# A change to a kernel

A Trainium2 kernel in raw Bass. Each change is traced through the code before it is run; then its result is given, and at the end why.

## The inputs

From the reference program:

~~~python
kernel_name = 'mk_lm_tower_d1_tok_ids512_r4_9efc51'
~~~

The reference program's inputs, by name, type and shape:

~~~text
x: int32 [32, 128]
itok_BS_0_21: int32 [32, 128]
L0_tok_W_embed: float32 [22, 128]
L0_tok_W_proj: float32 [128, 128]
L0_tok_b_proj: float32 [128]
L0_tok_W_gap: float32 [256]
L0_tok_b_gap: float32 [1]
L0_attn_Wq: float32 [8, 16]
L0_attn_Wk: float32 [8, 16]
L0_attn_Wv: float32 [8, 16, 16]
L0_attn_Wm: float32 [128, 128]
L0_ffn_Wg: float32 [128, 8]
L0_ffn_W: float32 [8, 128, 512]
L0_ffn_V: float32 [8, 128, 512]
L0_ffn_W2: float32 [8, 512, 128]
~~~

## The kernel

This version passes the check below. Parts that the changes do not touch are left out, as marked.

~~~python
import concourse.bass as bass
from concourse import mybir
from contextlib import ExitStack
def tower(nc, tok_x, tok_y, we_t, w_proj, b_proj, w_gap, b_gap, iota66, wqk_pl, wv_bd, w_m, w_g, w_up, v_up, w_down,
          eye, below, head_mask, row_consts, rank8, region0, out):
    f32 = mybir.dt.float32
    i32 = mybir.dt.int32
    ALU = mybir.AluOpType
    ACT = mybir.ActivationFunctionType
    AX = mybir.AxisListType
    NB, T, E = 32, 128, 128
    NV = we_t.shape[1]
    H = T // 2
    ROWS = 26
    BLKS = 5
    STEPS = ROWS * BLKS
    SKEW = 2
# ... lines 18 to 20 left out
    RT = BLKS * PITCH
    RING = 3 * ROWS
# ... lines 23 to 29 left out
    with ctx:
        def sb(name, shape, dt=f32):
            return ctx.enter_context(nc.sbuf_tensor(name, shape, dt))
        def pb(name, shape, dt=f32):
            return ctx.enter_context(nc.psum_tensor(name, shape, dt))
        def sem(name):
            return ctx.enter_context(nc.semaphore(name))
        th_dram = nc.dram_tensor("th_dram", (2, NB, T, T), f32).ap()
        g_dram = nc.dram_tensor("g_dram", (2, NB, T, T), f32).ap()
        x_dram = nc.dram_tensor("x_dram", (2, NB, T, T), f32).ap()
# ... lines 40 to 43 left out
        NQ = NB // 4
        TILES = 2 * NB * T // 128 + NX - 1
        HALF = NB // 2
        EARLY = 2 * HALF * T // 128 - NX + 1
# ... lines 48 to 82 left out
        run = sb("run", [128, NQ + 1, NX])
# ... lines 84 to 91 left out
        D = al("D", [128, 6 * H + 2 * RT * (H + 1) + (STEPS + RING + 3 * ROWS) * H])
        at, parts = 0, []
        for shape in ((2, 2, H), (2, H), (RT, H + 1), (RT, H + 1), (STEPS, H), (RING, H), (ROWS, 3, H)):
# ... lines 95 to 97 left out
            part = D[:, at:at + size]
            at += size
            parts.append(part.rearrange("p (a b c) -> p a b c", b=shape[1], c=shape[2]) if len(shape) == 3
                         else part.rearrange("p (a c) -> p a c", c=shape[1]))
        U, V, M, X, TH, N, C3 = parts
        free = D[:, at - (RING + 3 * ROWS) * H:at]
        tokx = TH[0:V3, SKEW:SKEW + NB * T // H, :].rearrange("p a c -> p (a c)").bitcast(i32)
# ... lines 105 to 107 left out
        ye = al("ye", [128, H + 2], i32)
        te = al("te", [128, H + 2])
# ... lines 110 to 120 left out
        gm = al("gm", [NV, NV])
        gpart = al("gpart", [NV, 3, NV], bf16)
        gleft = al("gleft", [NV, 2, NV])
        uv = al("uv", [NV, 2])
        cnt = al("cnt", [NV, 2, 4, NB])
        thr = al("thr", [T, NB, T])
        align.close()
        wup_hi, wup_lo, vup_hi, vup_lo = (
            sb(n, [128, NX, F], fr) for n in ("wup_hi", "wup_lo", "vup_hi", "vup_lo"))
        wdn = sb("wdn", [128, NX, FC, E])
        def parts_of(c):
            kind, e = c // NX, c % NX
            staged = stage[c % 2][:]
# ... lines 134 to 140 stand in the diff
        x1 = [sb(f"x1{k}", [T, 4, T]) for k in range(2)]
        xn = [sb(f"xn{k}", [T, 4, T]) for k in range(2)]
        xnt = [sb(f"xnt{k}", [128, 512]) for k in range(2)]
        rden = sb("rden", [128, T])
        heads_sb = sb("heads_sb", [128, 4, T])
        ybuf = sb("ybuf", [T, YR, T])
        ont = [sb(f"ont{k}", [128, 5 * T]) for k in range(2)]
        x3t = sb("x3t", [128, 512])
        sq = [sb(f"sq{k}", [128, 1024]) for k in range(3)]
        pt = [sb(f"pt{k}", [128, 1024]) for k in range(2)]
        qk_hi = sb("qk_hi", [128, 128], fr)
        qk_x = sb("qk_x", [128, 128])
        qk_k = sb("qk_k", [128, 128])
# ... lines 154 to 170 left out
        first = sb("first", [128, 4])
# ... lines 172 to 174 left out
        slot = sb("slot", [128, NQ, 2, 4], i32)
        tilesf = sb("tilesf", [128, TILES])
        tilf = sb("tilf", [128, 2, TILES])
        past = sb("past", [128, TILES, NX])
        ones8 = sb("ones8", [128, NX])
        xrow = [stage[k // 2][:, ROW * (k % 2):ROW * (k % 2) + ROW] for k in range(4)]
        yrow = [ybuf[:, k, :] for k in range(YR)]
        xcol_hi = [sb(f"xcol_hi{k}", [128, T], fr)[:, :] for k in range(2)]
        xcol_lo = [sb(f"xcol_lo{k}", [128, T], fr)[:, :] for k in range(2)]
        act_up = [sq[0][:, F * k:F * k + F] for k in range(2)]
        hid = [sq[1][:, F * k:F * k + F] for k in range(2)]
        hidt = xnt
        dest = sb("dest", [128, YR], i32)
        rowgate = sb("rowgate", [128, YR])
        ya = [sq[q // 2][:, 512 * (q % 2):512 * (q % 2) + 512].rearrange("p (b j) -> p b j", j=T)
# ... lines 190 to 196 stand in the diff
        s_cnt = sem("s_cnt")
        s_small = sem("s_small")
        s_smallv = sem("s_smallv")
        s_gyp = sem("s_gyp")
        s_gy = sem("s_gy")
        s_thp = sem("s_thp")
        s_thf = sem("s_thf")
        s_thr = sem("s_thr")
        s_th = [sem(f"s_th{c}") for c in range(BLKS)]
        s_gap = sem("s_gap")
        s_edge = sem("s_edge")
        s_init = sem("s_init")
# ... lines 209 to 212 left out
        s_lin = sem("s_lin")
# ... lines 214 to 216 left out
        s_lst = [sem(f"s_lst{c}") for c in range(BLKS)]
# ... lines 218 to 221 left out
        s_e2 = sem("s_e2")
        s_out = sem("s_out")
        s_ohy = sem("s_ohy")
        s_tokx = sem("s_tokx")
        s_thw = [sem(f"s_thw{c}") for c in range(BLKS)]
        s_qkh = sem("s_qkh")
        s_stage = [sem(f"s_stage{k}") for k in range(2)]
        s_whi = sem("s_whi")
        s_wlo = sem("s_wlo")
        s_wd = sem("s_wd")
        s_wraw = sem("s_wraw")
        s_sent = sem("s_sent")
        s_rkc = sem("s_rkc")
# ... lines 235 to 241 stand in the diff
        s_dv = sem("s_dv")
        s_xn = sem("s_xn")
        s_var = sem("s_var")
        s_lnv = sem("s_lnv")
        s_root = sem("s_root")
        s_hs = sem("s_hs")
        s_hx = sem("s_hx")
        s_xntp = sem("s_xntp")
        s_xnt = sem("s_xnt")
        s_va = sem("s_va")
        s_qkp = sem("s_qkp")
        s_qk = sem("s_qk")
# ... lines 254 to 271 left out
        s_x3t = sem("s_x3t")
# ... lines 273 to 295 left out
        s_yl = [sem(f"s_yl{q}") for q in range(NQ)]
# ... lines 297 to 299 left out
        def need(eng, s, n):
            if n > 0:
                eng.wait_ge(s, n)
        def shifted(t, row, rows, second):
            a = t[:, row:row + rows, 0:H]
            return bass.AP(tensor=a.tensor, offset=a.offset, ap=[a.ap[0], [H + 1, rows], [1, second], [1, H]])
        def cells(t, s, lo, hi):
            return t[:, s, lo:hi]
        def span(c, h):
            lo, hi = max(c * ROWS, SKEW * h), min((c + 1) * ROWS, T + SKEW * h)
            return lo, hi
        def lane_rows(t, d, h, lo, hi):
            lo, hi = lo - SKEW * h, hi - SKEW * h
            a = t[d, :, lo:hi, :] if d == 0 else t[d, :, T - hi:T - lo, :][:, ::-1, :]
            return a[:, :, H * h:H * h + H]
        def slot_of(i, r):
            return i * PITCH + r
        def above(k):
            return ps[:, 7, H * (k % 2):H * (k % 2) + H]
        def weights_of(s):
            bank = 1 + s % 6
            return ps[:, bank, 0:3 * H].rearrange("p (a c) -> p a c", c=H)
# ... lines 322 to 329 left out
        for i in range(BLKS):
# ... lines 331 to 333 left out
            for e in range(ROWS + LAG):
                edges += 1
                of_m, of_x = edge_rows(e)
                if of_m:
                    m_edge[i, of_m + SKEW] = edges
                if of_x:
                    x_edge[i, of_x + SKEW] = edges
# ... lines 341 to 344 left out
        def quad(piece, n, ahead):
            if (n + ahead) % 4 == 0 and 0 <= n + ahead < NB:
                piece((n + ahead) // 4)
        def late(piece, n, ahead, by):
            q = (n + ahead) // 4
            if (n + ahead) % 4 == 0 and 0 <= q < NQ - 3:
                piece(q)
            q = (n + ahead + by) // 4
            if (n + ahead + by) % 4 == 0 and NQ - 3 <= q < NQ:
                piece(q)
        def pta(n):
            return n + (n + 1) // 2
        def ptd(n):
            return n // 2
        def at_tile(k):
            return slice(k, k + 1) if isinstance(k, int) else bass.ds(k, 1)
        def round_of(k, c):
            return 16 * (k // 4 + 1) if isinstance(k, int) else (k - c) * 4 + 16
        def sent_rows(k, w):
            return 16 * (k // YR + 1) if isinstance(k, int) else k - w + 16
        def over(a, n):
# ... lines 366 to 371 stand in the diff
                                                < min(span(BLKS - 1, h)[1], (BLKS - 1) * ROWS + b)
                                                for a, b in zip(LAST, LAST[1:]) for h in range(2))]
        @block.sync
        def _(sp):
            sp.dma_start(toky[:], tok_y.partition_broadcast(NV)).then_inc(s_tok, 16)
            sp.dma_start(tokx[:], tok_x.partition_broadcast(V3)).then_inc(s_tokx, 16)
            sp.wait_ge(s_thf, NQ)
            sp.wait_ge(s_thr, NQ)
            for c in range(BLKS):
                lo, hi = c * ROWS, min((c + 1) * ROWS, T)
                sp.dma_start(th_dram[0][:, lo:hi, :].rearrange("b i j -> i b j"), thf[lo:hi, :, :]).then_inc(s_thw[c], 16)
                sp.dma_start(th_dram[1][:, T - hi:T - lo, :].rearrange("b i j -> i b j"),
                             thr[T - hi:T - lo, :, :]).then_inc(s_thw[c], 16)
                sp.wait_ge(s_thw[c], 32)
                sp.wait_ge(s_cnt, 2)
                for h in range(2):
                    lo, hi = span(c, h)
                    for d in range(2):
# ... lines 390 to 423 stand in the diff
                sp.dma_start(xf[:], x_dram[0, b].rearrange("b i j -> i b j")).then_inc(s_ldx, 16)
                sp.dma_start(xb[:], x_dram[1, b].rearrange("b i j -> i b j")).then_inc(s_ldx, 16)
            def load_weights(c):
                kind, e = c // NX, c % NX
                need(sp, s_whi, c - 1)
                need(sp, s_wlo, c - 1)
                sp.dma_start(stage[c % 2][:], (w_up, v_up)[kind][e]).then_inc(s_stage[c % 2], 16)
# ... lines 431 to 438 stand in the diff
                    load_down(n - CHUNKS)
            sp.wait_ge(s_pad0, 2)
            sp.dma_start(xd_dram[NX * REG:NX * REG + 128, :], padt[:]).then_inc(s_padw, 16)
            sp.wait_ge(s_whi, CHUNKS)
            sp.wait_ge(s_wlo, CHUNKS)
            def pad(e):
                sp.wait_ge(s_counts, 1)
                row = sp.value_load(tili[0:1, 2, e:e + 1], min_val=0, max_val=NX * REG)
                sp.dma_start(xd_dram[bass.ds(row, 128), :], padt[:]).then_inc(s_padw, 16)
            def rows_sent(quads, tables):
                for k in range(8):
                    sp.wait_ge(s_sc[k], 16 * quads)
# ... lines 451 to 459 left out
            for k in range(UNROLLED):
                if k == EARLY:
                    rows_sent(NQ, 2)
# ... lines 463 to 473 left out
            for q in range(NQ):
                b = slice(4 * q, 4 * q + 4)
# ... lines 476 to 478 left out
            for q in range(NQ):
                b = slice(4 * q, 4 * q + 4)
                sp.wait_ge(s_fin, 2 * q + 2)
                sp.dma_start(out[b].rearrange("b i j -> i b j"), h1[:, b, :]).then_inc(s_out, 16)
            sp.wait_ge(s_out, 16 * NQ)
        @block.tensor
        def _(pe):
            def three(dst, a, b, first=True, last=True):
                nc.tensor.matmul(dst, a[0], b[0], start=first, stop=False)
# ... lines 488 to 496 left out
            for q in range(NQ):
# ... lines 498 to 500 left out
            for q in range(NQ):
# ... lines 502 to 506 left out
                m.then_inc(s_thp, 1)
            pe.wait_ge(s_cnt, 3)
            pe.wait_ge(s_thf, 1)
            pe.wait_ge(s_thr, 1)
            pe.wait_ge(s_const, 16 * 10)
            pe.wait_ge(s_thf, 2)
            pe.wait_ge(s_thr, 2)
            nc.tensor.matmul(ps[:, 1, 0:E], raw_v[:], raw_m[:], start=True, stop=True)
            nc.tensor.matmul(ps[:, 0, 0:1], cnt[:, 0].rearrange("p r b -> p (r b)"), uv[:, 0:1], start=True, stop=False)
            nc.tensor.matmul(ps[:, 0, 0:1], cnt[:, 1].rearrange("p r b -> p (r b)"), uv[:, 1:2],
                             start=False, stop=True).then_inc(s_small, 1)
            pe.wait_ge(s_zd, 1)
            pe.wait_ge(s_gap, 1)
# ... lines 520 to 526 stand in the diff
            def project(q):
# ... lines 528 to 533 stand in the diff
                m.then_inc(s_qkp, 1)
            def distances(n):
                q, k = n // 4, n % 4
                g = slice(32 * k, 32 * k + 32)
                pe.wait_ge(s_kx, q + 1)
                need(pe, s_sq, n)
                for c in range(2):
                    m = nc.tensor.matmul(ps[:, 3 + c, :], qs[q % 2][g, :], kx[q % 2][g, 512 * c:512 * c + 512],
                                         start=True, stop=True)
                m.then_inc(s_d, 1)
            def turn_and_attend(n):
                turned = n - 1
                q, k = turned // 4, turned % 4
# ... lines 547 to 563 left out
                if n > 0:
                    for h in [*range(0, NH, 2), *range(1, NH, 2)]:
                        bank, at = (1, 0) if k == 3 else (7, T + T * k)
                        nc.tensor.matmul(ps[16 * (h - h % 2):16 * (h - h % 2) + 32, bank, at:at + T],
# ... lines 568 to 572 left out
                                             start=False, stop=(k == 3 and h % 2 == 1))
                    m.then_inc(s_o, 1)
            def spread(q):
                pe.wait_ge(s_rden, q + 1)
                pe.wait_ge(s_num, 2 * q + 2)
                for k in range(4):
                    m = nc.tensor.matmul(ps[:, 1, T * k:T * k + T], heads_sb[:, k, :], rden[:], start=True, stop=True)
                m.then_inc(s_bc, 1)
            def merge(q):
                pe.wait_ge(s_on, q + 1)
                for k in range(4):
                    c = slice(T * k, T * k + T)
                    m = nc.tensor.matmul(ps[:, 1, c], ont[q % 2][:, T + T * k:2 * T + T * k], wm_sb[:], start=True, stop=True)
# ... lines 586 to 599 stand in the diff
                    m = nc.tensor.matmul(ps[:, 2, 256 + NX * k:256 + NX * k + NX], x3t[:, T * k:T * k + T], wg_sb[:],
                                         start=True, stop=True)
                m.then_inc(s_lgp, 1)
            def ranks(q):
                pe.wait_ge(s_msk, q + 1)
                nc.tensor.matmul(ps[:, 2, 320:320 + NX * 5], below_sb[:], msk[:, :, :].rearrange("p b e -> p (b e)"),
                                 start=True, stop=False)
                for j in range(4):
                    of_batch = msk[:, j, :]
                    m = nc.tensor.matmul(ps[:, 2, 320 + NX * (j + 1):320 + NX * 5], ones_sb[:],
                                         bass.AP(tensor=of_batch.tensor, offset=of_batch.offset,
                                                 ap=[of_batch.ap[0], [0, 4 - j], of_batch.ap[1]]), start=False, stop=(j == 3))
                m.then_inc(s_rkp, 1)
# ... lines 613 to 618 left out
            def up(k, c, e):
                pe.wait_ge(s_xc, k + 1)
                pe.wait_ge(s_xcl, k + 1)
                for n, hi, lo, free in ((3, wup_hi, wup_lo, s_silu), (4, vup_hi, vup_lo, s_hid)):
                    if not (isinstance(k, int) and k < 1):
                        pe.wait_ge(free, k)
                    m = three(ps[:, n, :], (xcol_hi[c % 2], xcol_lo[c % 2]),
                              [w[:, bass.ds(e, 1), :].rearrange("p e f -> p (e f)") for w in (hi, lo)])
# ... lines 627 to 644 left out
            def experts_begin():
# ... lines 646 to 650 left out
                pe.wait_ge(s_num, 2 * NQ)
# ... lines 652 to 654 left out
            def pe_tiles(first, count):
                places = range(count)
                expert = {0: expert_of(first)}
                for n in places:
                    k, c = first + n, n % 4
# ... lines 660 to 667 left out
                    if n + 1 < count and (not isinstance(k, int) or k + 1 < TILES):
                        expert[n + 1] = expert_of(k + 1)
                    if not isinstance(k, int) or k >= 2:
                        down(k - 2, (c + 2) % 4, expert[n - 2])
            pe.wait_ge(s_const, 16 * 10)
            pe.wait_ge(s_consts, 6)
            pe.wait_ge(s_wraw, 1)
            for n in STEPS_OF_ATTENTION:
                pair(distances, n, 2)
                if 0 <= n <= NB:
                    turn_and_attend(n)
                k = n - START
                if k >= 0:
# ... lines 681 to 692 stand in the diff
                if k >= 1:
                    turn(k - 1, (k + 3) % 4)
                if k >= 2:
                    down(k - 2, (k + 2) % 4, expert.pop(k - 2))
                late(ranks, n, -15, 1)
            pe.wait_ge(s_table, 2)
            with pe.Fori(UNROLLED, ROUNDS_END, 8) as t:
                pe_tiles(t, 8)
            pe_tiles(ROUNDS_END, TILES - ROUNDS_END + 2)
        @block.scalar
        def _(act):
            for dst, src in ((wet_sb[:], we_t), (wproj_sb[:], w_proj), (bproj_sb[:], b_proj),
                             (wgap_sb[:], w_gap), (bgap_sb[:], b_gap), (iota_sb[:], iota66)):
# ... lines 706 to 732 left out
            def to_right_half(i, e):
                of_m, of_x = edge_rows(e)
                if of_m is not None:
                    act.wait_ge(s_row, i * ROWS + of_m)
                    m, m_to = M[0:64, slot_of(i, of_m), H:H + 1], M[64:128, slot_of(i, of_m + SKEW), 0:1]
                if of_x is not None:
                    act.wait_ge(s_lin, i * ROWS + of_x)
                    x, x_to = X[0:64, slot_of(i, of_x), H:H + 1], X[64:128, slot_of(i, of_x + SKEW), 0:1]
                if of_m is not None and of_x is not None:
                    edge(beside(m_to, x_to), beside(m, x))
                elif of_m is not None:
                    edge(m_to, m)
                else:
                    edge(x_to, x)
            for i in range(BLKS):
                if i > 0:
                    act.wait_ge(s_ren, 4 * i)
                    first = slot_of(i, 0)
                    edge(beside(M[64:128, first + SKEW, 0:1], X[64:128, first + SKEW, 0:1]),
                         beside(M[0:64, first, H:H + 1], X[0:64, first, H:H + 1]))
                for e in range(ROWS + LAG):
# ... lines 754 to 759 stand in the diff
                act.wait_ge(s_var, k)
                nc.scalar.activation(lnv[:, c, 0:n, :], var[:, c, 0:n, :], ACT.Ln).then_inc(s_lnv, 1)
                act.wait_ge(s_lnv, k)
                nc.scalar.activation(r1[:, c, 0:n, :], lnv[:, c, 0:n, :], ACT.Exp, scale=-0.5).then_inc(s_root, 1)
            rounds = [0]
            def posterior(q):
                act.wait_ge(s_e2, q + 1)
                nc.scalar.activation(h0q[q % 2][:], h0q[q % 2][:], ACT.Exp).then_inc(s_half, 1)
            def root_first(q):
                rounds[0] += 1
                root(rounds[0], 0, 2)
            def root_second(q):
# ... lines 772 to 775 left out
            def tokens_high(q):
                act.wait_ge(s_xntp, q + 1)
                need(act, s_qkp, q - 1)
                nc.scalar.activation(xnt[q % 2][:], ps[:, 0, :], ACT.Copy).then_inc(s_xnt, 1)
# ... lines 780 to 788 left out
            def qk_high(q):
                act.wait_ge(s_qkp, q + 1)
                need(act, s_qk, q)
                nc.scalar.activation(qk_hi[:], ps[:, 2, 0:T], ACT.Copy).then_inc(s_qkh, 1)
# ... lines 793 to 814 left out
            def inputs(q):
                act.wait_ge(s_x3tp, q + 1)
                need(act, s_lgp, q)
                nc.scalar.activation(x3t[:], ps[:, 0, :], ACT.Copy).then_inc(s_x3t, 1)
            def gates(q):
                act.wait_ge(s_df, q + 1)
                if q < NQ - 3:
# ... lines 822 to 833 left out
                nc.scalar.activation(act_up[c % 2], ps[:, 3, :], ACT.Silu).then_inc(s_silu, 1)
            def hidden_turned(k, c):
                act.wait_ge(s_htp, k + 1)
                if not (isinstance(k, int) and k < 2):
                    act.wait_ge(s_dn, k - 1)
                nc.scalar.activation(hidt[c % 2][:], ps[:, 5, :], ACT.Copy).then_inc(s_ht, 1)
            def act_tile(k, c, head=False, tail=0):
                if tail < 2:
                    silu(k, c)
                if tail < 1:
                    columns(k + 1, (c + 1) % 4)
                if not (head and k < 1) and tail < 3:
# ... lines 846 to 860 stand in the diff
                    columns(0, 0)
                k = n - START
                if 0 <= k < UNROLLED:
                    act_tile(k, k % 4, head=True)
            with act.Fori(UNROLLED, ROUNDS_END, 4) as t:
                for c in range(4):
                    act_tile(t + c, c)
            for k in range(ROUNDS_END, TILES + 1):
                act_tile(k, k % 4, tail=max(0, k - TILES + 2))
        @block.gpsimd
        def _(pool):
            pool.memset(padt[:], 0.0).then_inc(s_pad0, 1)
# ... lines 873 to 877 left out
            pool.memset(M[:, :, 0:1], NEG)
            pool.memset(X[:, :, 0:1], X0)
            pool.memset(X[:, 0, 1:H + 1], X0)
# ... lines 881 to 885 left out
            pool.memset(M[0:64, 0, 1:H + 1], NEG)
            pool.memset(M[0:64, 0, 0:1], 0.0)
            pool.memset(TH[0:64, T:STEPS, :], 0.0).then_inc(s_init, 1)
            pool.wait_ge(s_init, 2)
            pool.memset(M[64:128, 0, 1:H + 1], 0.0)
            pool.memset(TH[64:128, 0, :], 0.0)
            pool.memset(TH[64:128, 1, :], -NEG).then_inc(s_init, 1)
            for i in range(BLKS):
                for k in range(ROWS):
                    s, at = i * ROWS + k, slot_of(i, k)
                    n = N[:, s % RING, :]
                    pool.wait_ge(s_add, i * ADDS + k + 1)
                    pool.tensor_tensor(C3[:, k, 0:2, :], shifted(M, at, 1, 2),
                                       bass.AP(tensor=n.tensor, offset=n.offset,
                                               ap=[n.ap[0], [H, 1], [0, 2], [1, H]]),
                                       ALU.subtract).then_inc(s_diff, 1)
                    pool.tensor_tensor(C3[:, k, 2, :], M[:, at + 1, 0:H], n, ALU.subtract).then_inc(s_diff, 1)
            for c in range(BLKS):
                pool.wait_ge(s_lst[c], stored[c])
# ... lines 905 to 920 left out
            def inputs_normed(q):
                pool.wait_ge(s_hs, q + 1)
                for k in range(4):
                    m = pool.tensor_scalar(h1[:, 4 * q + k, :], h0q[q % 2][:, k, :], hs[:, q % 2, 0, k:k + 1],
                                           hs[:, q % 2, 1, k:k + 1], ALU.mult, ALU.add)
                m.then_inc(s_hx, 1)
            def weights(c):
                hi, lo, staged = parts_of(c)
                pool.wait_ge(s_stage[c % 2], 16 * (c // 2 + 1))
                pool.tensor_copy(hi, staged).then_inc(s_whi, 1)
                pool.wait_ge(s_whi, c + 1)
                pool.tensor_tensor(lo, staged, hi.bitcast(f32), ALU.subtract).then_inc(s_wlo, 1)
            def keys_of_heads(q):
                pool.wait_ge(s_qk, q + 1)
# ... lines 935 to 938 left out
                pool.wait_ge(s_x3, q + 1)
                pool.tensor_copy(pay[q % 3][:, :, 1, 0:E], pay[q % 3][:, :, 0, 0:E]).then_inc(s_x3c, 1)
            def sent(q):
                if q + 3 >= NQ:
                    return
                for k in range(8):
                    pool.wait_ge(s_sc[k], 16 * q + 16)
                pool.engine_nop().then_inc(s_sent, 1)
            def scatter(k, w):
                pool.wait_ge(s_dest, k + 1)
                pool.wait_ge(s_y, k + 1)
                pool.nop(nofuse=True)
# ... lines 951 to 960 stand in the diff
                    weights(n + 1)
                if n >= SCATTERS_FROM:
                    scatter(n - SCATTERS_FROM, (n - SCATTERS_FROM) % YR)
            for k in range(START + UNROLLED - SCATTERS_FROM, UNROLLED):
                scatter(k, k % YR)
            with pool.Fori(UNROLLED, YROUNDS_END, YR) as t:
                for j in range(YR):
                    scatter(t + j, (UNROLLED + j) % YR)
            for k in range(YROUNDS_END, TILES):
                scatter(k, k % YR)
        @block.vector
        def _(dve):
# ... lines 973 to 994 left out
            V_.reduce_sum(cnt[:, 1, 0, :], ohy[:, :].rearrange("p (b i) -> p b i", i=T), AX.X).then_inc(s_cnt, 1)
# ... lines 996 to 1000 left out
            V_.reduce_sum(cnt[:, 0, 0, :], ohx[0:NV, :].rearrange("p (b i) -> p b i", i=T), AX.X).then_inc(s_cnt, 1)
# ... lines 1002 to 1014 left out
            def row(t, s):
                return cells(t, s, 1, H + 1)
            for i in range(BLKS):
                def best_from_above(k):
                    at = slot_of(i, k)
# ... lines 1020 to 1022 left out
                    nc.vector.scalar_tensor_tensor(above(k), cells(M, at, 0, H), n2a[:, 0:1], row(M, at),
                                                   ALU.add, ALU.max).then_inc(s_above, 1)
                def weigh(k):
                    at = slot_of(i, k)
                    need(dve, s_lin, i * ROWS + k)
# ... lines 1028 to 1030 left out
                    x = shifted(X, at, 1, 2)
                    x = bass.AP(tensor=x.tensor, offset=x.offset, ap=[x.ap[0], x.ap[2], x.ap[3]])
                    nc.vector.tensor_tensor(U[:, k % 2], x, weights_of(i * ROWS + k)[:, 0:2, :], ALU.mult).then_inc(s_weigh, 1)
                def best_of_row(k):
                    s, at = i * ROWS + k, slot_of(i, k + 1)
# ... lines 1036 to 1040 left out
                    nc.vector.tensor_tensor_scan(row(M, at), above(k), TH[:, s, :], cells(M, at, 0, 1),
                                                 ALU.max, ALU.subtract).then_inc(s_row, 1)
                def sums(of_n, of_v):
                    if of_n is not None:
                        s = i * ROWS + of_n
                        dve.wait_ge(s_row, s + 1)
                        if of_n == 0 and i > 2:
                            dve.wait_ge(s_lst[i - 3], stored[i - 3])
                        m, th, n = row(M, slot_of(i, of_n + 1)), TH[:, s, :], N[:, s % RING, :]
# ... lines 1050 to 1058 left out
                def sum_of_row(k):
                    at = slot_of(i, k + 1)
# ... lines 1061 to 1063 left out
                    nc.vector.tensor_tensor_scan(row(X, at), weights_of(i * ROWS + k)[:, 2, :], V[:, k % 2, :], cells(X, at, 0, 1),
                                                 ALU.mult, ALU.add).then_inc(s_lin, 1)
# ... lines 1066 to 1076 left out
                if i < BLKS - 1:
                    def from_row(t, r):
                        a = t[:, slot_of(i, ROWS) + r, :]
                        return bass.AP(tensor=a.tensor, offset=a.offset, ap=[a.ap[0], [1, H + 2]])
                    dve.wait_ge(s_lin, (i + 1) * ROWS)
                    dve.wait_ge(s_edge, x_edge[i, ROWS + 1])
                    nc.vector.tensor_scalar(ye[:], from_row(X, 0).bitcast(i32), EXPONENT, None,
# ... lines 1084 to 1086 left out
                    nc.vector.tensor_scalar(from_row(X, 2).bitcast(i32), from_row(X, 0).bitcast(i32), MANTISSA, X0_BITS,
                                            ALU.bitwise_and, ALU.bitwise_or).then_inc(s_ren, 1)
                    dve.wait_ge(s_ren, 4 * i + 2)
                    nc.vector.tensor_tensor(from_row(M, 2), from_row(M, 0), te[:], ALU.add).then_inc(s_ren, 1)
            z = slot_of(BLKS - 1, ROWS)
            ends = slice(64, 96)
            dve.wait_ge(s_lin, STEPS)
            V_.tensor_scalar(xz[ends, :].bitcast(i32), X[ends, z, H:H + 1].bitcast(i32), MANTISSA, X0_BITS,
                             ALU.bitwise_and, ALU.bitwise_or).then_inc(s_zm, 1)
            V_.tensor_scalar(yz[ends, :], X[ends, z, H:H + 1].bitcast(i32), EXPONENT, None,
                             ALU.bitwise_and).then_inc(s_zm, 1)
            dve.wait_ge(s_zm, 2)
            link(V_.tensor_scalar(tz[ends, :], yz[ends, :], -float(X0_BITS), LN2 / ONE, ALU.add, ALU.mult))
            link(V_.scalar_tensor_tensor(mz[ends, :], tz[ends, :], n2a[ends, 0:1], M[ends, z, H:H + 1], ALU.add, ALU.add))
            dve.wait_ge(s_zl, 1)
            total = lz[ends, 0:1]
            V_.scalar_tensor_tensor(zdiag[ends, :],
                                    bass.AP(tensor=total.tensor, offset=total.offset, ap=[total.ap[0], [0, NB]]),
                                    mz[ends, 0:1], eye_sb[ends, ends], ALU.add, ALU.mult).then_inc(s_zd, 1)
            dve.wait_ge(s_zp, 1)
# ... lines 1107 to 1116 stand in the diff
                dve.wait_ge(s_ldx, 32 * (q + 1))
                link(V_.scalar_tensor_tensor(xf[:], xf[:], 1.0 / X0, xb[:, :, ::-1], ALU.mult, ALU.mult))
                dve.wait_ge(s_half, q + 1)
                V_.tensor_tensor(h[:], xf[:], h[:], ALU.mult).then_inc(s_h0, 1)
            def moments(c, src):
                for k in range(4):
                    m = V_.bn_stats(st6[:, k, :], src(k))
                link(m)
                for k in range(4):
                    m = V_.bn_aggr(mv[:, c, k, :], st6[:, k, :])
                link(m)
                m = V_.tensor_scalar(var[:, c, 0, :], mv[:, c, :, 1], EPS, None, ALU.add)
                if c == 0:
# ... lines 1130 to 1140 left out
            def first_moments(q):
                dve.wait_ge(s_h0, q + 1)
                moments(0, lambda k: h0q[q % 2][:, k, :])
            def first_norms(q):
                h = h0q[q % 2]
# ... lines 1146 to 1155 left out
            def queries_keys(q):
                dve.wait_ge(s_qkh, q + 1)
# ... lines 1158 to 1162 left out
                V_.tensor_scalar(qk_k[:], qk_x[:], rowc_sb[:, 3:4], rowc_sb[:, 4:5], ALU.mult, ALU.add).then_inc(s_qk, 1)
            def nearest(n):
                dve.wait_ge(s_sq, n + 1)
                need(dve, s_p, n - 2)
                V_.tensor_reduce(mn[:, n % 3, :], sq[n % 3][:].rearrange("p (h s) -> p h s", s=T), AX.X, ALU.min).then_inc(s_mn, 1)
# ... lines 1168 to 1179 left out
            def residual(q):
                dve.wait_ge(s_rp, q + 1)
                dve.wait_ge(s_hx, q + 1)
                b = slice(4 * q, 4 * q + 4)
# ... lines 1184 to 1195 left out
            def pick(src, k):
                link(V_.tensor_reduce(top[:, k, :], src, AX.X, ALU.max))
                link(V_.tensor_tensor(eq[:], src, over(top[:, k, :], NX), ALU.is_equal))
                link(V_.tensor_tensor(eq[:], eq[:], each(rank8_sb[:], 4), ALU.mult))
                link(V_.tensor_reduce(first[:], eq[:], AX.X, ALU.max))
                link(V_.tensor_tensor(ohk[:, k], each(rank8_sb[:], 4), over(first[:], NX), ALU.is_equal))
            def logits():
                return ps[:, 2, 256:288].rearrange("p (b e) -> p b e", e=NX)
            def choose_first(q):
                dve.wait_ge(s_lgp, q + 1)
                pick(logits(), 0)
            def choose_second(q):
                link(V_.scalar_tensor_tensor(lg2[:], ohk[:, 0], -1e30, logits(), ALU.mult, ALU.add))
                pick(lg2[:], 1)
                V_.tensor_tensor(msk[:, 0:4, :], ohk[:, 0], ohk[:, 1], ALU.add).then_inc(s_msk, 1)
# ... lines 1211 to 1217 stand in the diff
            def places(q):
                dve.wait_ge(s_rkc, q + 1)
                both = ohk[:, :, :, :].rearrange("p j b e -> p j (b e)")
                link(V_.tensor_tensor(both, both, each(rank[:].rearrange("p b e -> p (b e)"), 2), ALU.mult))
                link(V_.tensor_reduce(slotf[:], ohk[:], AX.X, ALU.add))
                V_.tensor_copy(slot[:, q], slotf[:]).then_inc(s_slot, 1)
            def gate_weights(q):
                V_.tensor_copy(pay[q % 3][:, :, :, E:E + 1].rearrange("p b j o -> p b (j o)"), tokf[:, 4 * q:4 * q + 4, :])
                weights = [pay[q % 3][:, :, j, E + 1:ROW].rearrange("p b o -> p (b o)") for j in range(2)]
                dve.wait_ge(s_ex, q + 1)
                if q < NQ - 3:
                    link(V_.tensor_scalar(gate[:, 0, :], gate[:, 1, :], 1.0, None, ALU.add))
# ... lines 1230 to 1235 left out
            def tile_experts(first, count):
                at = slice(0, count)
                link(V_.tensor_tensor_scan(ends, ones8[:], tiles, 0.0, ALU.mult, ALU.add))
                link(V_.tensor_tensor(past[:, at, :], over(tilesf[:, at], NX), each(ends, count), ALU.is_ge))
                link(V_.tensor_reduce(tilf[:, 0, at], past[:, at, 0:NX - 1], AX.X, ALU.add))
                V_.tensor_copy(tili[:, 1, first:first + count], tilf[:, 0, at])
            def tile_jumps(gap, count):
                at = slice(0, count)
                link(V_.tensor_tensor(past[:, at, :], past[:, at, :], each(gap, count), ALU.mult))
                link(V_.tensor_reduce(tilf[:, 1, at], past[:, at, :], AX.X, ALU.add))
            def early_counts():
                V_.memset(ones8[:], 1.0)
                V_.tensor_copy(tilesf[:], tili[:, 3, 0:TILES])
                dve.wait_ge(s_rkc, NQ // 2)
                link(V_.tensor_tensor(counts, run[:, NQ // 2, :], region_sb[:], ALU.subtract))
# ... lines 1251 to 1254 left out
            def early_tiles():
                tile_experts(0, EARLY)
                tile_jumps(jump, EARLY)
                at = slice(0, EARLY)
                link(V_.tensor_tensor(tilf[:, 1, at], tilf[:, 1, at], tilesf[:, at], ALU.add))
                V_.tensor_scalar(tili[:, 0, at], tilf[:, 1, at], 128.0, None, ALU.mult).then_inc(s_table, 1)
# ... lines 1261 to 1264 left out
            def all_counts():
                dve.wait_ge(s_rkc, NQ)
                V_.tensor_copy(tili[:, 2, 0:NX], run[:, NQ, :]).then_inc(s_counts, 1)
                link(V_.tensor_tensor(counts, run[:, NQ, :], region_sb[:], ALU.subtract))
# ... lines 1269 to 1278 left out
            def other_rows():
                tile_jumps(jump, TILES - EARLY)
                at = slice(0, TILES - EARLY)
                link(V_.scalar_tensor_tensor(tilf[:, 1, at], tilf[:, 1, at], done[:, 0:1], tilesf[:, at], ALU.add, ALU.add))
                V_.tensor_scalar(tili[:, 0, EARLY:TILES], tilf[:, 1, at], 128.0, float(NX * REG),
# ... lines 1284 to 1304 left out
                if not (isinstance(k, int) and k < YR):
                    dve.wait_ge(s_ys[w], sent_rows(k, w) - 16)
                V_.tensor_scalar(yrow[w], ps[:, 7, 0:E], rowgate[:, w:w + 1], None, ALU.mult).then_inc(s_y, 1)
            def dve_tile(k, c, w, head=False, tail=0):
                if tail < 2:
                    hidden(k, c)
                if tail < 1:
                    column_low(k + 1, (c + 1) % 4)
                if tail < 2:
                    destination(k, c, w)
                if not (head and k < 2):
                    gated(k - 2, (w + YR - 2) % YR)
# ... lines 1317 to 1334 stand in the diff
                for at, part in ((TABLE_AT, early_counts), (TABLE_AT, early_tiles), (TABLE_AT + 2, early_done),
                                 (NB + 12, all_counts), (NB + 13, other_counts), (NB + 14, other_tiles), (NB + 15, other_rows)):
                    if n == at:
                        part()
                if n == START - 1:
                    column_low(0, 0)
                k = n - START
                if 0 <= k < UNROLLED:
                    dve_tile(k, k % 4, k % YR, head=True)
            with dve.Fori(UNROLLED, YROUNDS_END, YR) as t:
                for j in range(YR):
                    dve_tile(t + j, j % 4, (UNROLLED + j) % YR)
            for k in range(YROUNDS_END, TILES + 2):
                dve_tile(k, k % 4, k % YR, tail=max(0, k - TILES + 2))
            for q in range(NQ):
                b = slice(4 * q, 4 * q + 4)
# ... lines 1351 to 1354 left out
def kernel(**inputs):
# ... lines 1356 to 1375 left out
    for h in range(NH):
        r = slice(HD * h, HD * h + HD)
# ... lines 1378 to 1405 left out
~~~

## The check

Each version is built for the chip and then run in the instruction-level simulator with its race detector on. The run must end, and the outputs must be finite and agree with the reference within bounds. A version can fail by a data race, a semaphore race, a deadlock, NaN or inf, wrong values, a read of memory that it has not written, or a refusal by the build. The simulator fills memory that was never written with NaN and refuses most reads of bytes that still belong to an earlier tile. The race detector takes semaphore waits and drains, with what follows from them, as order. Queue order serves between TensorE's matmuls and transposes, except in the row-tile case below; on another engine it does not order a compute instruction's write after an earlier compute instruction's read, whatever the distance. It also counts as data races, when nothing orders them, two engines on one PSUM bank and 32-partition quadrant, reads included; two matmuls from different row tiles of one tiling mode into one bank and quadrant; and two Pool instructions in which different Q7 cores both read or both write the same 16 partitions, the cores being counted from each operand's start partition. A wait on an engine's compute instruction covers its earlier compute instructions. Most reads of SBUF or PSUM bytes last written under another tensor's name are refused, padding included.

## Change 1, to the kernel above

~~~diff
--- before.py
+++ after.py
@@ -134,7 +134,7 @@
             hi, lo = ((wup_hi, wup_lo), (vup_hi, vup_lo))[kind]
             return hi[:, e, :], lo[:, e, :], staged
         h0q = [sb(f"h0q{k}", [T, 4, T]) for k in range(2)]
-        gb = sb("gb", [T, 4, T])
+        gb = [sb(f"gb{k}", [T, 4, T]) for k in range(2)]
         xf = sb("xf", [T, 4, T])
         xb = sb("xb", [T, 4, T])
         stage = [sb(f"stage{k}", [128, F]) for k in range(2)]
@@ -190,7 +190,7 @@
               for q in range(NQ - 2)] + [t[:, :, :] for t in x1]
         yb = [t.rearrange("p (b j) -> p b j", j=T) if len(t.shape) == 2 else t for t in
               [pt[0][:, 0:512], pt[0][:, 512:1024], pt[1][:, 0:512], pt[1][:, 512:1024],
-               h0q[0][:, :, :], h0q[1][:, :, :], gb[:, :, :], xf[:, :, :]]]
+               h0q[0][:, :, :], h0q[1][:, :, :], gb[0][:, :, :], xf[:, :, :]]]
         s_in = sem("s_in")
         s_tok = sem("s_tok")
         s_oh = sem("s_oh")
@@ -235,7 +235,7 @@
         s_xcl = sem("s_xcl")
         s_const = sem("s_const")
         s_consts = sem("s_consts")
-        s_ldq = sem("s_ldq")
+        s_ldq = [sem(f"s_ldq{k}") for k in range(2)]
         s_half = sem("s_half")
         s_h0 = sem("s_h0")
         s_ldx = sem("s_ldx")
@@ -366,6 +366,21 @@
             return bass.AP(tensor=a.tensor, offset=a.offset, ap=[a.ap[0], a.ap[1], [0, n]])
         def each(a, n):
             return bass.AP(tensor=a.tensor, offset=a.offset, ap=[a.ap[0], [0, n], a.ap[1]])
+        def store_rows(eng, c, first, end, gauge=True, linear=True):
+            for h in range(2):
+                lo, hi = span(c, h)
+                lo, hi = max(lo, c * ROWS + first), min(hi, c * ROWS + end)
+                if lo >= hi:
+                    continue
+                at = slot_of(c, lo - c * ROWS + 1)
+                for d in range(2):
+                    lanes = slice(64 * h + 32 * d, 64 * h + 32 * d + 32)
+                    rows = M[lanes, at:at + hi - lo, 1:H + 1] if d else N[lanes, lo % RING:lo % RING + hi - lo, :]
+                    if gauge:
+                        eng.dma_start(lane_rows(g_dram, d, h, lo, hi), rows).then_inc(s_lst[c], 16)
+                    if linear:
+                        eng.dma_start(lane_rows(x_dram, d, h, lo, hi),
+                                      X[lanes, at:at + hi - lo, 1:H + 1]).then_inc(s_lst[c], 16)
         CHUNKS = 2 * NX
         LAST = (0, 12, 19, ROWS - SKEW, ROWS)
         stored = [128] * (BLKS - 1) + [64 * sum(max(span(BLKS - 1, h)[0], (BLKS - 1) * ROWS + a)
@@ -390,34 +405,21 @@
                         lane = 64 * h + 32 * d
                         sp.dma_start(TH[lane:lane + 32, lo:hi, :],
                                      lane_rows(th_dram, d, h, lo, hi)).then_inc(s_th[c], 16)
-            def store_rows(c, first, end):
-                for h in range(2):
-                    lo, hi = span(c, h)
-                    lo, hi = max(lo, c * ROWS + first), min(hi, c * ROWS + end)
-                    if lo >= hi:
-                        continue
-                    at = slot_of(c, lo - c * ROWS + 1)
-                    for d in range(2):
-                        lanes = slice(64 * h + 32 * d, 64 * h + 32 * d + 32)
-                        gauge = M[lanes, at:at + hi - lo, 1:H + 1] if d else N[lanes, lo % RING:lo % RING + hi - lo, :]
-                        sp.dma_start(lane_rows(g_dram, d, h, lo, hi), gauge).then_inc(s_lst[c], 16)
-                        sp.dma_start(lane_rows(x_dram, d, h, lo, hi),
-                                     X[lanes, at:at + hi - lo, 1:H + 1]).then_inc(s_lst[c], 16)
             for c in range(BLKS - 1):
                 sp.wait_ge(s_lin, ROWS * (c + 1))
-                store_rows(c, 0, ROWS)
+                store_rows(sp, c, 0, ROWS)
             for first, end in zip(LAST, LAST[1:]):
                 sp.wait_ge(s_lin, STEPS - ROWS + end)
-                store_rows(BLKS - 1, first, end)
+                store_rows(sp, BLKS - 1, first, end, linear=(first < LAST[2]))
             for c in range(BLKS):
                 sp.wait_ge(s_lst[c], stored[c])
             def load_gauge(q):
                 need(sp, s_xn, q - 1)
                 need(sp, s_hx, q - 1)
-                need(sp, s_e2, q)
+                need(sp, s_e2, q - 1)
                 b = slice(4 * q, 4 * q + 4)
-                sp.dma_start(h0q[q % 2][:], g_dram[0, b].rearrange("b i j -> i b j")).then_inc(s_ldq, 16)
-                sp.dma_start(gb[:], g_dram[1, b].rearrange("b i j -> i b j")).then_inc(s_ldq, 16)
+                sp.dma_start(h0q[q % 2][:], g_dram[0, b].rearrange("b i j -> i b j")).then_inc(s_ldq[q % 2], 16)
+                sp.dma_start(gb[q % 2][:], g_dram[1, b].rearrange("b i j -> i b j")).then_inc(s_ldq[q % 2], 16)
             def load_linear(q):
                 need(sp, s_h0, q)
                 b = slice(4 * q, 4 * q + 4)
@@ -431,8 +433,8 @@
             def load_down(e):
                 sp.dma_start(wdn[:, e, :, :], w_down[e].rearrange("(c p) n -> p c n", p=128)).then_inc(s_wd, 16)
             for n in STEPS_OF_ATTENTION:
-                quad(load_linear, n, 14)
-                quad(load_gauge, n, 17)
+                quad(load_linear, n, 10)
+                quad(load_gauge, n, 13)
                 if 0 <= n + 3 < CHUNKS:
                     load_weights(n + 3)
                 if CHUNKS <= n < CHUNKS + NX:
@@ -520,7 +522,7 @@
             nc.tensor.matmul(ps[:, 0, 0:NB], ones_f[64:96, :], zdiag[64:96, :], start=True, stop=True).then_inc(s_zp, 1)
             def turn_tokens(q):
                 pe.wait_ge(s_xn, q + 1)
-                need(pe, s_x3t, q - 4)
+                need(pe, s_x3t, q - 3)
                 for k in range(4):
                     m = nc.tensor.transpose(ps[:, 0, T * k:T * k + T], xn[q % 2][:, k, :], eye_sb[:])
                 m.then_inc(s_xntp, 1)
@@ -528,6 +530,7 @@
                 r = q % 2
                 pe.wait_ge(s_xnt, q + 1)
                 need(pe, s_msk, q - 4)
+                need(pe, s_rkc, q - 4)
                 for k in range(4):
                     m = nc.tensor.matmul(ps[32 * k:32 * k + 32, 2, 0:T], wqk_sb[:], xnt[r][:, T * k:T * k + T],
                                          start=True, stop=True)
@@ -586,14 +589,14 @@
                 m.then_inc(s_rp, 1)
             def turn_inputs(q):
                 pe.wait_ge(s_x3, q + 1)
-                pe.wait_ge(s_xnt, min(q + 5, NQ))
+                pe.wait_ge(s_xnt, min(q + 4, NQ))
                 need(pe, s_x3t, q)
                 for k in range(4):
                     m = nc.tensor.transpose(ps[:, 0, T * k:T * k + T], pay[q % 3][:, k, 0, 0:E], eye_sb[:])
                 m.then_inc(s_x3tp, 1)
             def gate_logits(q):
                 pe.wait_ge(s_x3t, q + 1)
-                pe.wait_ge(s_qk, min(q + 5, NQ))
+                pe.wait_ge(s_qk, min(q + 4, NQ))
                 need(pe, s_msk, q)
                 need(pe, s_rkc, q)
                 for k in range(4):
@@ -681,12 +684,12 @@
                     expert[k] = expert_of(k)
                     up(k, k % 4, expert[k])
                     column(k + 1, (k + 1) % 4)
-                quad(turn_tokens, n, 8)
+                quad(turn_tokens, n, 5)
                 quad(spread, n, -5)
-                late(gate_logits, n, -13, 1)
+                quad(gate_logits, n, -12)
                 quad(merge, n, -6)
                 quad(turn_inputs, n, -10)
-                quad(project, n, 5)
+                quad(project, n, 4)
                 if n == START - 1:
                     experts_begin()
                     column(0, 0)
@@ -754,6 +757,10 @@
                     to_right_half(i, e)
                     if 0 <= e - 2 < ROWS:
                         coefficients(i, e - 2)
+            act.wait_ge(s_lin, STEPS - SKEW)
+            store_rows(act, BLKS - 1, LAST[2], LAST[3], gauge=False)
+            act.wait_ge(s_lin, STEPS)
+            store_rows(act, BLKS - 1, LAST[3], LAST[4], gauge=False)
             act.wait_ge(s_zm, 2)
             nc.scalar.activation(lz[64:96, :], xz[64:96, :], ACT.Ln, scale=2.0 ** 60).then_inc(s_zl, 1)
             def root(k, c, n):
@@ -846,15 +853,15 @@
                     hidden_turned(k - 1, (c + 3) % 4)
             for n in STEPS_OF_ATTENTION:
                 pair(square, n, 2)
-                quad(root_first, n, 9)
-                quad(qk_high, n, 4)
+                quad(root_first, n, 5)
+                quad(qk_high, n, 3)
+                quad(tokens_high, n, 4)
                 pair(exponentials, n, 1)
                 pair(turned, n, 0)
                 quad(numerators, n, -4)
                 quad(root_second, n, -8)
-                quad(tokens_high, n, 7)
                 quad(inputs, n, -11)
-                quad(posterior, n, 13)
+                quad(posterior, n, 9)
                 quad(values, n, 2)
                 quad(gates, n, -15)
                 if n == START - 1:
@@ -951,10 +958,10 @@
                 pool.indirect_dma_start(y_dram, bass.IndirectOffsetOnAxis(dest[:, w:w + 1], 0), yrow[w], None,
                                         bounds_check=2 * NB * T - 1, oob_is_err=False).then_inc(s_ys[w], 16)
             for n in STEPS_OF_ATTENTION:
-                quad(keys_of_heads, n, 4)
                 quad(sent, n, -20)
+                quad(keys_of_heads, n, 3)
                 quad(copy_inputs, n, -10)
-                quad(inputs_normed, n, 9)
+                quad(inputs_normed, n, 5)
                 if n >= 16 and (n - 16) // 4 < NQ:
                     send((n - 16) // 4, n % 4)
                 if 0 <= n + 1 < CHUNKS:
@@ -1107,10 +1114,10 @@
             link(V_.tensor_scalar(nvt[:], ps[:, 0, 0:NB], -1.0, LNX0, ALU.mult, ALU.add))
             def log_posterior(q):
                 h = h0q[q % 2]
-                dve.wait_ge(s_ldq, 32 * (q + 1))
+                dve.wait_ge(s_ldq[q % 2], 32 * (q // 2 + 1))
                 for k in range(4):
                     m = V_.scalar_tensor_tensor(h[:, k, :], h[:, k, :], nvt[:, 4 * q + k:4 * q + k + 1],
-                                                gb[:, k, ::-1], ALU.add, ALU.add)
+                                                gb[q % 2][:, k, ::-1], ALU.add, ALU.add)
                 m.then_inc(s_e2, 1)
             def posterior(q):
                 h = h0q[q % 2]
@@ -1211,7 +1218,7 @@
                 V_.tensor_tensor(gate[:, 0, :], top[:, 1, :], top[:, 0, :], ALU.subtract).then_inc(s_df, 1)
             def read_ranks(q):
                 dve.wait_ge(s_rkp, q + 1)
-                dve.wait_ge(s_qkh, min(q + 6, NQ))
+                dve.wait_ge(s_qkh, min(q + 5, NQ))
                 need(dve, s_rkc, q)
                 V_.tensor_tensor(rank[:], ps[:, 2, 320:320 + 4 * NX].rearrange("p (b e) -> p b e", e=NX), each(run[:, q, :], 4), ALU.add)
                 V_.tensor_tensor(run[:, q + 1, :], ps[:, 2, 320 + 4 * NX:320 + 5 * NX], run[:, q, :], ALU.add).then_inc(s_rkc, 1)
@@ -1317,18 +1324,18 @@
             for n in STEPS_OF_ATTENTION:
                 pair(nearest, n, 2)
                 late(read_ranks, n, -16, 1)
-                quad(queries_keys, n, 4)
+                quad(queries_keys, n, 3)
                 quad(residual, n, -7)
                 late(second_moments, n, -7, -1)
-                quad(log_posterior, n, 15)
                 pair(turned, n, 0)
                 quad(normalise, n, -5)
                 quad(second_norms, n, -9)
                 late(choose_first, n, -14, 1)
                 quad(choose_second, n, -14)
-                quad(first_norms, n, 9)
-                quad(posterior, n, 12)
-                quad(first_moments, n, 10)
+                quad(first_norms, n, 5)
+                quad(posterior, n, 8)
+                quad(log_posterior, n, 12)
+                quad(first_moments, n, 6)
                 quad(denominators, n, -4)
                 late(places, n, -16, 1)
                 quad(gate_weights, n, -16)
~~~

### Trace

**1. The hunks in order.**
- `gb` becomes two [T,4,T] tiles (2 KiB per partition each), and `yb` now names `gb[0]`.
- `s_ldq` becomes two semaphores by parity of q.
- `store_rows(eng, ...)` is hoisted. SP drops the X stores of the last two row ranges of block 4, and ACT issues them on `s_lst[4]`.
- `load_gauge`: `need(s_e2, q)` becomes `q-1`.
- SP leads go 14→10 and 17→13.
- PE: `turn_tokens` needs x3t q-3, `project` also needs rkc q-4, `turn_inputs` and `gate_logits` wait for q+4. Leads change to turn_tokens 5, project 4, gate_logits -12.
- ACT, Pool and DVE leads change. `read_ranks` waits qkh q+5. `log_posterior` moves after `posterior`, and `tokens_high` moves up.

**2. Does the `s_lst[4]` count still add up?** `span(4,0)` is 104..128 and `span(4,1)` is 104..130. `LAST` gives ranges 104-116, 116-123, 123-128 and 128-130, the last for h=1 only. That is 7 range/half pairs × 64 = 448 in `stored[4]`.
- SP posts 2×2×64 = 256, then gauge only 64 + 32.
- ACT posts 64 + 32. The total is 448.

The printed waits on this semaphore, by SP and Pool, are for `stored[c]`, which needs every increment from both queues. No smaller value is waited for.

**3. Are the rows that ACT stores finished?** `act.wait_ge(s_lin, STEPS - SKEW)` is 128 = 104 + 24, so rows below `LAST[3]`=24 are scanned. The second call waits for 130. Both read `X[..., 1:H+1]`, the scan's output. ACT has already issued all its edges and coefficients, so DVE can reach 130. The transfer is fp32 to fp32 with no cast, legal from ACT. Reuse of D's bytes by SP and Pool stands behind the `s_lst` waits.

**4. `gb` and `h0q`.** `load_gauge(2)` overwrites `h0q[0]` and `gb[0]`. It needs s_xn≥1 and s_hx≥1 (norms of q=0 on DVE and Pool) and s_e2≥1, which is `log_posterior(0)`, the last reader of `gb[0]`. For q=7 it needs s_e2≥6, so q=5 has been read. `log_posterior(q)` waits `32*(q//2+1)`: 32, 32, 64, 64, ..., 128. The next load of that parity is issued only after s_e2 passes, and therefore after the earlier wait. No partial increments mix. `yb` takes `gb[0][:, :, :]` under the same tensor name. Its loading lines are left out.

**5. Can SP and DVE wait on each other?** SP runs load_gauge(q) at n=4q-13 and load_linear(q) at 4q-10. DVE runs log_posterior 4q-12, posterior 4q-8, first_moments 4q-6, first_norms 4q-5.
- load_gauge(q) needs first_norms(q-2), at 4q-13, which DVE issues before log_posterior(q).
- load_linear(q) needs posterior(q-1), at 4q-12.
- SP's weight load at 4q-11 needs Pool's `weights` there. Pool by then has inputs_normed(q-2) at 4q-13, fed by first_norms(q-2) at 4q-13.
- ACT posterior(q) at 4q-9 follows log_posterior(q).

For q=0 the steps are -13, -12, -10, -9, -8. No cycle appears.

**6. Do the `s_var` rounds still match?** DVE issues fm3 at 6, sm0 at 7, fm4 at 10, sm1 at 11, ..., fm7 at 22, sm4 at 23, sm5 at 28. ACT issues rf3 at 7, rs0 at 8, rf4 at 11, rs1 at 12, ..., rf7 at 23, rs4 at 24, rs5 at 28. The sequences agree. How `first_norms` counts its `s_root` rounds is left out. On ACT a counter, `rounds[0]`, does it.

**7. Token chain.** The steps are root_first 4q-5, first_norms 4q-5, turn_tokens 4q-5, tokens_high 4q-4, project 4q-4, qk_high 4q-3, queries_keys 4q-3, keys_of_heads 4q-3. The first distance of q is 4q, with lead 2. The body of `pair` is left out; read as one piece per step, it comes at 4q-2, after the keys. Inside step 4q-4 ACT runs `tokens_high` before `exponentials`, and PE's `project` is last, so each waits only on earlier work.

**8. Bank 0.** `turn_tokens(g+4)` at 4g+11 needs x3t≥g+1, so ACT's `inputs(g)` has read. `turn_inputs(g)` at 4g+10 waits xnt≥g+4, so `tokens_high(g+3)` (ACT 4g+8) has read. The writers are both TensorE. At PE step 4g+11, `turn_and_attend` precedes `turn_tokens`, so ACT can pass `turned` and reach `inputs(g)`.

**9. Bank 2: can project(g+4) collide with choose_first(g)?** At n=12 PE runs gate_logits(0), then project(4). project(4) needs msk and rkc of 0 only, and `choose_first(0)` waits only `s_lgp`≥1. By itself that pair is unordered. On DVE, however, `queries_keys(4)` is at 4·4-3=13, and choose_first(0) is at 14. `queries_keys` has `dve.wait_ge(s_qkh, 5)`, which follows `qk_high(4)` and so project(4). The read starts after that write and after the ACT read. The same holds for g=1..3 at 4g+13 and 4g+14. From g=4 on there is no project(8). Project's `start=True` clears has_written bits, not data, as the Trainium skill's PSUM page states; the logits are single matmuls, so their values stay.

**10. The other bank 2 pairs.**
- project(g+5) at 4g+16 needs msk≥g+1 and the added rkc≥g+1, so `choose_second(g)` and `read_ranks(g)` are done.
- ranks(g) waits msk≥g+1, which follows queries_keys(g+4).
- gate_logits(g) waits qk≥g+4, so qk_high(g+3) and queries_keys(g+3) are done. It also needs rkc≥g, read_ranks(g-1), at DVE 4g+12. That read needs ranks(g-1) at PE 4g+11 and qkh≥g+4, ACT 4g+9: no cycle.
- project(q+1) at PE 4q comes after distances(4q), whose `s_kx` wait follows `s_qk`≥q+1. It also waits tokens_high(q+1), issued after qk_high(q).
- The ranks accumulation group is contiguous on PE, so project's bit clear cannot fall inside it.

**11. The lead of gate_logits for g<5.** It moved to 4g+12. `inputs(g)` is at ACT 4g+11 and `turn_inputs(g)` at PE 4g+10, so its data wait is met earlier. For g≥5 it was 4g+12 already, and choose_first is at 4g+13.

**12. Space.** The growth is 2 KiB per partition, in the set allocated after `align.close()`. The total cannot be formed from the printed lines.

**13. Weighing.** No printed line gives a fault. The riskiest new access is project(4) writing bank 2 beside the unread logits; `dve.wait_ge(s_qkh, q + 1)` in `queries_keys`, one step before `choose_first`, closes it. What remains is in left-out lines, chiefly the `s_root` counts and `pair`. The forecast is a pass.

Verdict before the run: it passes the check (chance of passing: 82 in 100).

### Result

The version passed the check.

## Why change 1 passed

A near version failed with a semaphore race:

~~~text
SemaphoreRace: DVE (I-10610) waits for semaphore $157 s_ldq >= 32, which can be met by SP (I-163) (incremented it to 16), SP (I-164) (incremented it to 32) and also by SP (I-167) (incremented it to 48), SP (I-168) (incremented it to 64): on hardware the wait may pass after either.
~~~

From that version to this one:

~~~diff
--- before.py
+++ after.py
@@ -236,5 +236,5 @@
         s_const = sem("s_const")
         s_consts = sem("s_consts")
-        s_ldq = sem("s_ldq")
+        s_ldq = [sem(f"s_ldq{k}") for k in range(2)]
         s_half = sem("s_half")
         s_h0 = sem("s_h0")
@@ -419,6 +419,6 @@
                 need(sp, s_e2, q - 1)
                 b = slice(4 * q, 4 * q + 4)
-                sp.dma_start(h0q[q % 2][:], g_dram[0, b].rearrange("b i j -> i b j")).then_inc(s_ldq, 16)
-                sp.dma_start(gb[q % 2][:], g_dram[1, b].rearrange("b i j -> i b j")).then_inc(s_ldq, 16)
+                sp.dma_start(h0q[q % 2][:], g_dram[0, b].rearrange("b i j -> i b j")).then_inc(s_ldq[q % 2], 16)
+                sp.dma_start(gb[q % 2][:], g_dram[1, b].rearrange("b i j -> i b j")).then_inc(s_ldq[q % 2], 16)
             def load_linear(q):
                 need(sp, s_h0, q)
@@ -1115,5 +1115,5 @@
             def log_posterior(q):
                 h = h0q[q % 2]
-                dve.wait_ge(s_ldq, 32 * (q + 1))
+                dve.wait_ge(s_ldq[q % 2], 32 * (q // 2 + 1))
                 for k in range(4):
                     m = V_.scalar_tensor_tensor(h[:, k, :], h[:, k, :], nvt[:, 4 * q + k:4 * q + k + 1],
~~~

The easiest place to break is the gauge load. With two `gb` buffers, `load_gauge` now has `need(sp, s_e2, q - 1)`. For q=1 that asks for nothing, so the loads of q=0 and q=1 can be in flight together, 32 increments each.

The near version counted both on one `s_ldq`. Its message says the DVE wait for 32 can be met by SP I-163 and I-164, and also by I-167 and I-168. These are likely `load_gauge(0)` and `load_gauge(1)`. The DMA page gives the rule: DMAs finish on up to 16 engines independently, so two in flight need a semaphore each when a wait counts one of them without the other. It reports stale data on trn2 when they share one. The near version on a chip is not run.

Here `s_ldq[q % 2]` with `32 * (q // 2 + 1)` separates them. The next load of the same parity, q+2, waits for `s_e2` ≥ q+1, which `log_posterior(q)` posts after its own wait has passed. The same condition guards reuse of `gb[q % 2]`. In the kernel before, `need(sp, s_e2, q)` kept load q behind `log_posterior(q-1)`, so one semaphore was enough.

The new bank 2 overlap is closed by `dve.wait_ge(s_qkh, q + 1)` in `queries_keys`, one step ahead of `choose_first`, and by `need(pe, s_rkc, q - 4)` for the rank reads.

The trace in hindsight. The forecast was right. Step 4 decides it: it takes the parity waits 32, 32, 64, 64, ..., 128 and shows that the next load of a parity stands behind the earlier wait. Steps 9 and 10 close bank 2, and step 2's 256 + 64 + 32 + 64 + 32 = 448 holds.

Step 13 ranks bank 2 as the riskiest access, while the near run points at the increments that step 4 closed.

Step 6 left the `s_root` counts of `first_norms` open, step 7 assumed the body of `pair`, and step 12 could not form the space total. Steps 7 and 10 also lean on the left-out body of `keys_of_heads` for `s_kx`. The pass settles these for the simulator and the build only.

To carry over. When a second buffer lets a load start one round earlier, check whether a wait that counts one load can now be met by increments of another load in flight on the same semaphore; if it can, give each buffer its own, with the wait values recounted per buffer.
